# A change to a kernel

A Trainium2 kernel in Tile for eight cores. Each change is traced through the code before it is run; then its result is given, and at the end why.

## The inputs

From the reference program:

~~~python
kernel_name = 'mk_xattn_seq_d2_seqx_r2_433d2f'
~~~

The reference program's inputs, by name, type and shape, before any split over the cores:

~~~text
x: bfloat16 [4, 1024, 512]
ctx_1024: bfloat16 [4, 1024, 512]
L0_xattn_Wq1: bfloat16 [16, 512, 32]
L0_xattn_Wk1: bfloat16 [16, 512, 32]
L0_xattn_Wv1: bfloat16 [16, 512, 32]
L0_xattn_Wq2: bfloat16 [16, 512, 32]
L0_xattn_Wk2: bfloat16 [16, 512, 32]
L0_xattn_Wv2: bfloat16 [16, 512, 32]
L0_xattn_ln1_g: bfloat16 [512]
L0_xattn_ln1_b: bfloat16 [512]
L0_xattn_ln2_g: bfloat16 [512]
L0_xattn_ln2_b: bfloat16 [512]
L0_xattn_ln3_g: bfloat16 [512]
L0_xattn_ln3_b: bfloat16 [512]
L0_xattn_fc1_w: bfloat16 [512, 512]
L0_xattn_fc1_b: bfloat16 [512]
L0_xattn_fc2_w: bfloat16 [512, 512]
L0_xattn_fc2_b: bfloat16 [512]
~~~

## The kernel

This version passes the check below. Parts that the changes do not touch are left out, as marked.

~~~python
import numpy as np
import ml_dtypes
import concourse.bass as bass
import concourse.tile as tile
from concourse import mybir
from concourse.masks import make_identity
from concourse.libnrt import PhysicalAddress, get_dma_mask_from_physical, logical_to_physical_core_id
from concourse.kernels.custom_comms.operand import DstId, remote_transfer
BF = mybir.dt.bfloat16
F32 = mybir.dt.float32
ALU = mybir.AluOpType
ACTF = mybir.ActivationFunctionType
AX = mybir.AxisListType
H, D, DK, S, B = 16, 512, 32, 1024, 4
EPS = 1e-5
NPT = 16
PVLAG = 7
GROUPS = [list(range(8))]
# ... lines 19 to 23 left out
def _consts():
# ... lines 25 to 30 left out
    tkey = np.zeros((3, S), np.float32)
# ... lines 32 to 40 left out
    for cp in range(2):
        for m in range(4):
            tidx2[:, cp * 4 + m] = 256 * m + 2 * p + cp
    tkey[2] = tidx2.T.reshape(-1)
    return diag.astype(ml_dtypes.bfloat16), tidx, tidx2, tkey, tq
def kernel(tc, ins, outs):
    nc = tc.nc
    x, ctx = ins["x"], ins["ctx_1024"]
    W = {k: ins["L0_xattn_" + k] for k in (
        "Wq1", "Wk1", "Wv1", "Wq2", "Wk2", "Wv2", "ln1_g", "ln1_b", "ln2_g", "ln2_b",
# ... lines 51 to 62 left out
    from contextlib import ExitStack
    PE, ACT, DVE, POOL = (mybir.EngineType.PE, mybir.EngineType.Activation,
                          mybir.EngineType.DVE, mybir.EngineType.Pool)
    with ExitStack() as es:
        cp = es.enter_context(tc.tile_pool(name="const", bufs=1))
        big = es.enter_context(tc.tile_pool(name="big", bufs=1))
        stg = es.enter_context(tc.tile_pool(name="stg", bufs=3))
        ptp = es.enter_context(tc.tile_pool(name="pt", bufs=NPT))
        wk = es.enter_context(tc.tile_pool(name="wk", bufs=2))
        sm = es.enter_context(tc.tile_pool(name="sm", bufs=3))
        psp = es.enter_context(tc.tile_pool(name="ps", bufs=1, space=bass.MemoryType.PSUM))
        es.enter_context(tc.manual_schedule(engines={PE, ACT, DVE, POOL}))
        def bank(b, shape, dtype=F32):
            two = int(np.prod(shape[1:])) * (2 if dtype == BF else 4) > 2048
            return psp.tile(shape, dtype, name="bk%d%s" % (b, "w" if two else ""), offset=2048 * b)
        def pair_exchange(moves):
            dsts = [d for d, _ in moves]
            with tc.collective(replica_groups=GROUPS, shared_outs=dsts, sems=2) as cc:
                passed = cc.remote_sem_update_broadcast(cc.sems[1]).ins
                n = 0
                for arm in tc.SwitchCoreId([POOL], n=128):
# ... lines 84 to 87 left out
                    for d, s in moves:
                        cc.remote_dma_fused([remote_transfer(
                            dst_ids=[DstId(rid=pa.rid, pnc=pa.pnc)], dma_engine_mask=mask,
                            remote_sem=cc.sems[0].sem, src=s, dst=d)])
                cc.wait_inc(cc.sems[0], n, acquire=dsts)
                cc.wait_inc(cc.sems[1], passed.remote_sem_inc(), acquire=dsts)
        x_sb = big.tile([128, 8, D], BF, name="x_sb", tag="A")
# ... lines 95 to 98 left out
        def load_half(name, eng, pool, dst=None, which=None):
            t = pool.tile([128, 8, 4, DK], BF, name="wst" if pool is stg else "w_" + name) if dst is None else dst
            wv = W[name].rearrange("(c h) (p j) k -> c p h (j k)", c=2, p=128)
            eng.dma_start(out=t[:].rearrange("p h j k -> p h (j k)") if dst is None else t,
                          in_=wv[bass.ds(par if which is None else which, 1)].squeeze(0))
            return t
        def relayout(dst, src, eng=None):
            (eng or nc.vector).tensor_copy(dst.rearrange("p j (h k) -> p h j k", k=DK), src)
        wk1n = load_half("Wk1", nc.sync, stg)
        wq1n = load_half("Wq1", nc.scalar, stg)
        wv1 = load_half("Wv1", nc.sync, big)
        x0T = cp.tile([128, 4], BF, name="x0T")
        nc.scalar.dma_start(out=x0T[:], in_=x[0, 0].rearrange("(p j) -> p j", p=128))
        diag = cp.tile([128, 2, 128], BF, name="diag")
        nc.scalar.dma_start(out=diag[:], in_=diag_d[bass.ds(par, 1)].squeeze(0).rearrange("p q a i -> p q (a i)"))
        tidx = cp.tile([128, 8], F32, name="tidx")
        nc.scalar.dma_start(out=tidx[:], in_=tidx_d[bass.ds(par, 1)].squeeze(0))
        ctx_sb = big.tile([128, 2, 4, D], BF, name="ctx_sb")
        cv = ctx[0].rearrange("(m p two) d -> two p m d", p=128, two=2)
        for c in range(2):
            nc.sync.dma_start(out=ctx_sb[:, c], in_=cv[c])
        xo = big.tile([128, 4, D], BF, name="xo")
        xov = x[0].rearrange("(m p two) d -> two p m d", p=128, two=2)
        wk2n = load_half("Wk2", nc.sync, stg)
        wv2 = load_half("Wv2", nc.sync, big)
# ... lines 124 to 128 left out
        for nme in ("fc1_w", "fc2_w"):
            t = stg.tile([128, 4, D], BF, name="wst")
            nc.sync.dma_start(out=t[:], in_=W[nme].rearrange("(c p) i -> p c i", p=128))
            fcn.append(t)
        tidx2 = cp.tile([128, 8], F32, name="tidx2")
        nc.sync.dma_start(out=tidx2[:], in_=tidx2_d[:, :])
        cols = cp.tile([128, 5, 4], BF, name="cols")
        for i, (nme, pat) in enumerate((("fc1_b", "(c p) -> p c"), ("ln2_g", "(c p) -> p c"), ("ln2_b", "(c p) -> p c"),
                                        ("ln3_g", "(p c) -> p c"), ("ln3_b", "(p c) -> p c"))):
            nc.sync.dma_start(out=cols[:, i, :], in_=W[nme].rearrange(pat, p=128))
        bc = {}
        for nme in ("ln1_g", "ln1_b", "ln2_g", "ln2_b", "fc2_b", "ln3_g", "ln3_b"):
            t = cp.tile([128, D], BF, name="bc_" + nme)
            nc.sync.dma_start(out=t[:], in_=W[nme][:].partition_broadcast(128))
            bc[nme] = t
        ident = cp.tile([128, 128], BF, name="ident")
        make_identity(nc, ident[:])
        ones = cp.tile([128, 128], BF, name="ones")
        nc.vector.memset(ones[:], 1.0)
        mhalf = cp.tile([128, 1], F32, name="mhalf")
        nc.vector.memset(mhalf[:], -0.5)
        colf = cp.tile([128, 5, 4], F32, name="colf")
        def vcopy(o, i):
            nc.vector.tensor_copy(o, i)
        def acopy(o, i):
            nc.scalar.copy(o, i)
        K1T = big.tile([128, 2, S], BF, name="K1T")
        Q1T = big.tile([128, 2, 2, 512], BF, name="Q1T")
        V1 = big.tile([128, 8, 8, 33], BF, name="V1")
        xT = big.tile([128, 4, S], BF, name="xT", tag="E")
        wk1 = big.tile([128, 4, 256], BF, name="wk1")
        wq1 = big.tile([128, 4, 256], BF, name="wq1")
        wk2 = big.tile([128, 4, 256], BF, name="wk2")
        wq2 = big.tile([128, 4, 512], BF, name="wq2")
        ctxT = big.tile([128, 4, S], BF, name="ctxT")
        V2 = [big.tile([128, 8, 8, 33], BF, name="V2_%d" % i) for i in range(2)]
        lens = cp.tile([128, 2, H], F32, name="lens")
        dnx = [0]
        def dn(shape, dtype=F32):
            dnx[0] ^= 1
            return bank(6 + dnx[0], shape, dtype)
        def qcols(k, qs):
            return xT[:, k, :].rearrange("p (j two i) -> p j two i", two=2, i=64)[:, :, qs, :]
        def projT(dst, w, chunk, rhs_of_k, cpy, b=None):
            ps = dn([128, 512]) if b is None else bank(b, [128, 512])
# ... lines 174 to 176 left out
            cpy(dst, ps[:])
        def k1_half(chunk, half, cpy=vcopy, b=None):
            projT(K1T[:, chunk, half * 512:(half + 1) * 512], wk1, chunk,
                  lambda k: xT[:, k, half * 512:(half + 1) * 512], cpy, b)
        def q1_part(chunk, qs, part, cpy=vcopy, b=None):
            ps = dn([128, 256]) if b is None else bank(b, [128, 256])
# ... lines 183 to 186 left out
            cpy(Q1T[:, qs, chunk, 256 * part:256 * part + 256], ps[:])
        def q1_set(chunk, qs, cpy=vcopy, b=None):
            projT(Q1T[:, qs, chunk, :], wq1, chunk, lambda k: qcols(k, qs), cpy, b)
        def vproj2(dst, w, src, t, cpy=vcopy, b=None):
            ps = dn([128, 2, 256]) if b is None else bank(b, [128, 2, 256])
# ... lines 192 to 195 left out
            cpy(dst[:, t:t + 2, :, 0:32], ps[:].rearrange("p t (h k) -> p t h k", k=32))
        def block_q0(q0, name, n):
            bd = cp.tile([128, n, 4], BF, name="bd_" + name)
            nc.vector.memset(bd[:], 0.0)
            for j in range(4):
                vcopy(bd[32 * j:32 * j + 32, :, j], q0[32 * j:32 * j + 32, :])
# ... lines 202 to 207 left out
        def row0_count(ps, n, m1):
            nz = sm.tile([128, 8, H], F32, name="nz")[:, :, 0:n]
            nc.vector.tensor_scalar(nz, ps[:], 0.0, None, op0=ALU.not_equal)
            if m1 is not None:
                nc.vector.tensor_tensor(nz, nz, m1.unsqueeze(2).broadcast_to([128, 8, n]), op=ALU.mult)
            cnt = sm.tile([128, H], F32, name="cnt")[:, 0:n]
            nc.vector.tensor_reduce(cnt, nz.rearrange("p t h -> p h t"), axis=AX.X, op=ALU.add)
            cntb = sm.tile([128, H], BF, name="cntb")[:, 0:n]
            vcopy(cntb, cnt)
            return cntb
        def allsum(cntb, n, b=None):
            pl = dn([128, n]) if b is None else bank(b, [128, n])
            nc.tensor.matmul(pl[:], ones[:], cntb, start=True, stop=True)
            return pl
        def len_mask(pl, n, tix, ln):
            vcopy(ln, pl[:])
            vm = sm.tile([128, 8, H], F32, name="vm")[:, :, 0:n]
            nc.vector.tensor_tensor(vm, tix[:].unsqueeze(2).broadcast_to([128, 8, n]),
                                    ln.unsqueeze(1).broadcast_to([128, 8, n]), op=ALU.is_lt)
            return vm
        def mask_v(V, vm, h0, n, eng):
            eng.tensor_tensor(V[:, :, h0:h0 + n, :], V[:, :, h0:h0 + n, :],
                              vm.unsqueeze(3).broadcast_to([128, 8, n, 33]), op=ALU.mult)
        nc.gpsimd.memset(V1[:, :, :, 32], 1.0)
        nc.gpsimd.memset(V2[0][:, :, :, 32], 1.0)
        def x_tile(j, cpy):
            ps = bank((6, 7, 4, 5)[j % 4], [128, 4, 128], BF)
            for k in range(4):
                nc.tensor.transpose(ps[:, k, :], x_sb[:, j, k::4], ident[:])
            cpy(xT[:, :, j * 128:(j + 1) * 128], ps[:])
        for j in range(4):
            x_tile(j, acopy if j % 2 else vcopy)
        relayout(wk1[:], wk1n)
        relayout(wq1[:], wq1n)
        for j in range(4, 6):
            x_tile(j, acopy)
        k1_half(0, 0, acopy, 6)
        q1_part(0, 1, 0, vcopy, 7)
        k1_half(1, 0, acopy, 0)
        q1_part(1, 1, 0, vcopy, 1)
        for j in range(6, 8):
            x_tile(j, acopy if j == 6 else vcopy)
        q0ps = bank(5, [128, 2])
        q0 = cp.tile([128, 2], BF, name="q0")
        m0 = cp.tile([128, 4], F32, name="m0")
        def phase1_gen():
            for t in range(0, 8, 2):
                vproj2(V1, wv1, xT, t, vcopy)
                yield
                if t == 2:
# ... lines 258 to 261 left out
                    vcopy(q0[:], q0ps[:])
                    bd1 = block_q0(q0, "q1", 2)
            k1_half(0, 1)
            yield
            k1_half(1, 1)
            yield
            q1_part(0, 0, 0)
            q1_part(1, 0, 0)
            yield
            ps = dn([128, 8, 8])
            row0_energy(ps, lambda ch: K1T[:, ch], bd1, 2)
            cb = row0_count(ps, 8, None)
            yield
            q1_part(0, 1, 1)
            q1_part(1, 1, 1)
            pl = allsum(cb, 8)
            vm = len_mask(pl, 8, tidx, lens[:, 0, 0:8])
            for h0 in (0, 4):
                mask_v(V1, vm[:, :, h0:h0 + 4], h0, 4, nc.vector)
            yield
            q1_part(0, 0, 1)
            q1_part(1, 0, 1)
            yield
            for k in range(4):
                ps = dn([128, S], BF)
                for j in range(8):
                    nc.tensor.transpose(ps[:, j * 128:(j + 1) * 128], ctx_sb[:, j // 4, j % 4, k::4], ident[:])
                (acopy if k % 2 else vcopy)(ctxT[:, k, :], ps[:])
                if k == 1:
                    relayout(wk2[:], wk2n)
                if k == 3:
                    relayout(wq2[:], wq2n[:])
                    vcopy(colf[:], cols[:])
                yield
            for ch in range(2):
                for half in range(2):
                    projT(K2T[0][:, ch, half * 512:(half + 1) * 512], wk2, ch,
                          lambda k: ctxT[:, k, half * 512:(half + 1) * 512], acopy if half else vcopy)
                    yield
            for t in range(0, 8, 2):
                vproj2(V2[0], wv2, ctxT, t, vcopy)
                yield
            yield
            pair_exchange([(K2T[1], K2T[0]), (V2[1][:], V2[0][:])])
            yield
        fT = [big.tile([128, 4, D], BF, name="fT%d" % n) for n in range(2)]
        def fc_gen():
            for n in range(2):
                for i in range(4):
                    ps = bank(7, [128, 512], BF)
                    for o in range(4):
                        nc.tensor.transpose(ps[:, o * 128:(o + 1) * 128], fcn[n][:, o, i * 128:(i + 1) * 128], ident[:])
                    vcopy(fT[n][:, i, :], ps[:])
                    yield
        def step(g, n=1):
            for _ in range(n):
                if next(g, "end") == "end":
                    return False
            return True
        K2all = big.tile([128, 2, 2, S], BF, name="K2all", tag="A")
        K2T = [K2all[:, i] for i in range(2)]
        z1 = big.tile([128, 4, D], F32, name="z1", tag="C")
        zo = big.tile([128, 4, 256], F32, name="zo")
        zx = big.tile([128, 4, 256], BF, name="zx")
        zr = [big.tile([128, 2, 256], BF, name="zr%d" % i) for i in range(2)]
        Dall = big.tile([128, 2, 4, H], F32, name="Dall")
        pend = []
        pvt = {}
        def burst1(qs, m, ch, js):
            d = 64 if js[0] == 2 * m + 1 else 0
            n = 128 * len(js)
            tiles = [bank(2 * p, [128, 2, 512]) for p in range(2)]
            for i, j in enumerate(js):
# ... lines 335 to 340 left out
            for p in range(2):
# ... lines 342 to 344 left out
                nc.scalar.activation(pt[:, :, d:n], tiles[p][:, :, d:n], ACTF.Exp, scale=SCALE)
                if d:
                    nc.gpsimd.tensor_tensor(pt[:, :, 64:192], pt[:, :, 64:192],
                                            diag[:, qs].unsqueeze(1).broadcast_to([128, 2, 128]), op=ALU.mult)
                pts.append(pt)
            pend.append((qs, m, ch, js, pts))
        units = []
        for qs, m in ((1, 0), (1, 1), (0, 0), (0, 1), (1, 2), (1, 3), (0, 2), (0, 3)):
            for ch in range(2):
                if m < 2:
                    units.append((qs, m, ch, [1, 0] if m == 0 else [3, 2, 0, 1]))
                else:
                    units.append((qs, m, ch, [0, 1, 2, 3]))
                    units.append((qs, m, ch, [5, 4] if m == 2 else [7, 6, 4, 5]))
        def add_own(m, z1):
            cs = bass.ds(co, 256)
            nc.vector.scalar_tensor_tensor(z1[:, m, cs], zo[:, m, :], m0[:, m:m + 1], xo[:, m, cs],
                                           op0=ALU.mult, op1=ALU.add)
        def add_recv(m, z1):
            cs = bass.ds(cn, 256)
            nc.vector.scalar_tensor_tensor(z1[:, m, cs], zr[m // 2][:, m % 2, :], m0[:, m:m + 1], xo[:, m, cs],
                                           op0=ALU.mult, op1=ALU.add)
        co = nc.snap(par * 256)
        cn = nc.snap(npar * 256)
        def pv1(qs, m, ch, js, pts):
            first, last = js[0] in (0, 1, 3), js[0] == 2 * m + 1
            if ch == 0 and first:
                pvt[0] = bank(4 + m % 2, [128, 8, 33])
            pv = pvt[0]
            for r in range(4):
                for i, j in enumerate(js):
                    nc.tensor.matmul(pv[:, 4 * ch + r, :], pts[r // 2][:, r % 2, i * 128:(i + 1) * 128],
                                     V1[:, j, 4 * ch + r, :], start=(ch == 0 and r == 0 and first and i == 0),
                                     stop=(last and i == len(js) - 1), skip_group_check=True)
            if ch == 1 and last:
                dv = Dall[:, 0, m, 8 * qs:8 * qs + 8]
                vcopy(dv, pv[:, :, 32])
                ri = sm.tile([128, 8], F32, name="ri")
                nc.vector.reciprocal(ri[:], dv)
                nc.vector.tensor_tensor((zx if qs else zo)[:, m, :].rearrange("p (h k) -> p h k", k=32),
                                        pv[:, :, 0:32], ri[:].unsqueeze(2).broadcast_to([128, 8, 32]), op=ALU.mult)
                if qs == 0:
                    add_own(m, z1)
        def ln_stats(y):
            st = sm.tile([128, 6], F32, name="st")
            nc.vector.bn_stats(st[:], y)
            mv = sm.tile([128, 2], F32, name="mv")
            nc.vector.bn_aggr(mv[:], st[:])
            nc.vector.tensor_scalar(mv[:, 1:2], mv[:, 1:2], EPS, None, op0=ALU.add)
            rs = sm.tile([128, 1], F32, name="rs")
            nc.gpsimd.tensor_tensor(rs[:], mv[:, 1:2], mhalf[:], op=ALU.pow)
            return mv, rs
        def ln_apply(o, y, mv, rs, g, b):
            nc.vector.scalar_tensor_tensor(y, y, mv[:, 0:1], g, op0=ALU.subtract, op1=ALU.mult)
            nc.vector.scalar_tensor_tensor(o, y, rs[:], b, op0=ALU.mult, op1=ALU.add)
        def gain_bias(o, xh, g, b, eng):
            t = wk.tile([128, D], F32, name="gb")
            eng.tensor_tensor(t[:], xh[:], g, op=ALU.mult)
            eng.tensor_tensor(o[:], t[:], b, op=ALU.add)
        def transpose4(src_bf, strided, b):
            ps = bank(b, [128, 512], BF)
            for k in range(4):
                s = src_bf[:, k::4] if strided else src_bf[:, k * 128:(k + 1) * 128]
                nc.tensor.transpose(ps[:, k * 128:(k + 1) * 128], s, ident[:])
            return ps
        def evac_gb(ps, ig, name, engs):
            xt = wk.tile([128, 4, 128], BF, name=name)
            for k in range(4):
                src = ps[:, k * 128:(k + 1) * 128]
                if engs[k] == "A":
                    nc.scalar.activation(xt[:, k, :], src, ACTF.Identity, scale=colf[:, ig, k:k + 1],
                                         bias=colf[:, ig + 1, k:k + 1])
                else:
                    nc.vector.tensor_scalar(xt[:, k, :], src, colf[:, ig, k:k + 1], colf[:, ig + 1, k:k + 1],
                                            op0=ALU.mult, op1=ALU.add)
            return xt
        x1b = big.tile([128, 4, D], BF, name="x1b")
        mine = cp.tile([128, 8], BF, name="mine")
        m1o = cp.tile([128, 4], F32, name="m1o")
        Q2T = big.tile([128, 4, 512], BF, name="Q2T")
        def ln1(m, zt=None):
# ... lines 426 to 457 stand in the diff
            q02 = cp.tile([128, 2, 2], BF, name="q02")
            q0v = sel[:, 0, 4:8].rearrange("p (a c) -> p a c", a=2)
            vcopy(q02[:, 0, :], q0v[:, bass.ds(par, 1)].squeeze(1))
            vcopy(q02[:, 1, :], q0v[:, bass.ds(npar, 1)].squeeze(1))
            bd2 = block_q0(q02[:].rearrange("p a c -> p (a c)"), "q2", 4)
# ... lines 463 to 485 stand in the diff
            t = bank(2 * (scr[0] % 3), shape)
            scr[0] += 1
            return t
        z2s = {}
        pv2t = [None]
        def burst2(m, ch, half, mid):
            tiles = [next_sc([128, 2, 4, 128]) for _ in range(2)]
            kt = k2ch(ch)
            for tt in range(4):
                t = half * 4 + tt
                for r in range(4):
                    nc.tensor.matmul(tiles[r // 2][:, r % 2, tt, :], kt[32 * r:32 * r + 32, t * 128:(t + 1) * 128],
                                     Q2T[32 * r:32 * r + 32, ch, m * 128:(m + 1) * 128], start=True, stop=True)
            pts = []
            for p in range(2):
                pt = ptp.tile([128, 2, 4, 128], BF, name="pt")
                nc.scalar.activation(pt[:], tiles[p][:], ACTF.Exp, scale=SCALE)
                pts.append(pt)
                if p == 0:
                    for f in mid:
                        f()
            pend.append((m, ch, half, pts))
        def pv2(m, ch, half, pts):
            if ch % 2 == 0 and half == 0:
                pv2t[0] = bank(6, [128, 8, 33])
            pv = pv2t[0]
            for r in range(4):
                for tt in range(4):
                    t = half * 4 + tt
                    hh = 4 * (ch % 2) + r
                    nc.tensor.matmul(pv[:, hh, :], pts[r // 2][:, r % 2, tt, :], V2[ch // 2][:, t, hh, :],
                                     start=(hh == 0 and t == 0), stop=(t == 7), skip_group_check=True)
            if ch % 2 == 1 and half == 1:
                oc = ch // 2
                if oc == 0:
                    z2s[m] = wk.tile([128, D], F32, name="z2")
# ... lines 522 to 559 stand in the diff
                for i in range(4):
                    nc.tensor.matmul(ps[:, o * 128:(o + 1) * 128], fT[0][:, i, o * 128:(o + 1) * 128], xt[:, i, :],
# ... lines 562 to 625 stand in the diff
            dfl = Dall[:].rearrange("p a m h -> p (a m h)")
            nc.vector.tensor_scalar(lo[:], dfl, SAFE_LO, None, op0=ALU.is_ge)
# ... lines 628 to 633 stand in the diff
            bads = cp.tile([128, 8, 2], BF, name="bads")
            with tc.collective(replica_groups=GROUPS, shared_outs=[bads[:]], sems=1) as cc:
                (recv,) = cc.sems
# ... lines 637 to 643 stand in the diff
            nc.vector.tensor_reduce(fm[:], fps[:], axis=AX.X, op=ALU.max)
# ... lines 645 to 650 stand in the diff
            step(bg, 2 if sl < 6 else 1)
            while len(pend) > (LAG1 if sl < 10 else max(2, 16 - sl)):
                pv1(*pend.pop(0))
            if sl == 8:
                nc.vector.tensor_reduce(m0[:], xo[:], axis=AX.X, op=ALU.max, apply_absolute_value=True)
                nc.vector.tensor_scalar(m0[:], m0[:], 0.0, None, op0=ALU.is_gt)
            if sl == 9:
                pair_exchange([(zr[0][:], zx[:, 0:2])])
            if sl == 18:
                pair_exchange([(zr[1][:], zx[:, 2:4])])
            if 12 <= sl < 16:
                nc.gpsimd.tensor_scalar(bb[:, sl - 12, :], bc["fc2_b"][:], m0[:, sl - 12:sl - 11], None, op0=ALU.mult)
            if sl in (13, 15, 22):
# ... lines 664 to 707 stand in the diff
                nc.tensor.matmul(ps[:, half * 512:(half + 1) * 512], qt, kt[:, half * 512:(half + 1) * 512],
                                 start=True, stop=True)
            nc.vector.tensor_scalar(pen[:], tkey[:], lim, -3e38, op0=ALU.is_gt, op1=ALU.mult)
            if mrow is None:
                nc.vector.tensor_tensor(e[:], ps[:], pen[:], op=ALU.add)
            else:
                nc.vector.tensor_tensor(e[:], ps[:], mrow[:], op=ALU.mult)
                nc.vector.tensor_tensor(e[:], e[:], pen[:], op=ALU.add)
            nm = sm.tile([128, 1], F32, name="nm")
            nc.vector.tensor_reduce(nm[:], e[:], axis=AX.X, op=ALU.max, negate=True)
            nc.vector.tensor_scalar(nm[:], nm[:], float(SCALE), None, op0=ALU.mult)
            P = ptp.tile([128, S], BF, name="pt")
            den = sm.tile([128, 1], F32, name="rsum")
            nc.scalar.activation(P[:], e[:], ACTF.Exp, bias=nm[:], scale=SCALE, accum_out=den[:])
            pst = bank(7, [128, S], BF)
            for t in range(8):
                nc.tensor.transpose(pst[:, t * 128:(t + 1) * 128], P[:, t * 128:(t + 1) * 128], ident[:])
            PT = ptp.tile([128, S], BF, name="pt")
            vcopy(PT[:], pst[:])
            po = bank(6, [128, 33])
            for t in range(8):
                nc.tensor.matmul(po[:], PT[:, t * 128:(t + 1) * 128], vt(t), start=(t == 0), stop=(t == 7))
            nc.vector.reciprocal(den[:], den[:])
            nc.vector.tensor_scalar(z, po[:, 0:32], den[:], mk, op0=ALU.mult, op1=ALU.mult)
        flag = nc.values_load(flagi[0:1, 0:1], min_val=0, max_val=128)
        with tc.If(flag > 0):
            lenm = sm.tile([128, 2, H], F32, name="lenm")
            tq = sm.tile([128, 2, 4], F32, name="tq")
            nc.sync.dma_start(out=tq[:], in_=tq_d[bass.ds(par, 1)].squeeze(0))
            tkey = stg.tile([128, S], F32, name="wst")
            pen = stg.tile([128, S], F32, name="wst")
            mrow = stg.tile([128, S], F32, name="wst")
            e = big.tile([128, S], F32, name="e_max", tag="E")
            nc.sync.dma_start(out=tkey[:], in_=tkey_d[bass.ds(par, 1), :].squeeze(0).partition_broadcast(128))
            nc.vector.tensor_scalar(lenm[:, 0, 0:8], lens[:, 0, 0:8], -1.0, None, op0=ALU.add)
            z1s = big.tile([128, 4, D], F32, name="z1", tag="C")
            ga_tags[:] = "CCCC"
            for qs in (1, 0):
                for m in range(4):
                    for h in range(8):
                        ch, r = h // 4, h % 4
                        lim = sm.tile([128, 1], F32, name="nm1")
                        nc.vector.tensor_tensor(lim[:], tq[:, qs, m:m + 1], lenm[:, 0, h:h + 1], op=ALU.min)
                        attn_max(e, pen, Q1T[32 * r:32 * r + 32, qs, ch, m * 128:(m + 1) * 128],
                                 K1T[32 * r:32 * r + 32, ch], lambda t: V1[:, t, h, :], tkey, lim[:], None,
                                 (zx if qs else zo)[:, m, 32 * h:32 * h + 32], 1.0)
                if qs:
                    pair_exchange([(zr[0][:], zx[:, 0:2])])
                    pair_exchange([(zr[1][:], zx[:, 2:4])])
            for m in range(4):
# ... lines 758 to 766 stand in the diff
                dg = wk.tile([128, 128], BF, name="xh")
                nc.vector.tensor_scalar(dg[:], ident[:], m1k[:, t:t + 1], None, op0=ALU.mult)
                nc.tensor.matmul(ps[:, t * 128:(t + 1) * 128], ones[:], dg[:], start=True, stop=True)
            vcopy(mrow[:], ps[:])
            for t in range(0, 8, 2):
                vproj2(V2[0], wv2, ctxT, t, vcopy, 4)
            pair_exchange([(V2[1][:], V2[0][:])])
            for v in V2:
                nc.vector.tensor_tensor(v[:, :, :, 0:32], v[:, :, :, 0:32],
                                        m1k[:].unsqueeze(2).unsqueeze(3).broadcast_to([128, 8, 8, 32]), op=ALU.mult)
            nc.sync.dma_start(out=tkey[:], in_=tkey_d[2, :].partition_broadcast(128))
            nc.vector.tensor_scalar(lenm[:, 1, :], lens[:, 1, :], -1.0, None, op0=ALU.add)
            for m in range(4):
                z2s[m] = wk.tile([128, D], F32, name="z2")
                for oc in range(2):
                    zz = wk.tile([128, 8, 32], F32, name="zz")
                    for h in range(8):
                        ch, r = 2 * oc + h // 4, h % 4
                        attn_max(e, pen, Q2T[32 * r:32 * r + 32, ch, m * 128:(m + 1) * 128],
# ... lines 786 to 792 stand in the diff
~~~

## The check

Each version is built for the chip and then run in the instruction-level simulator with its race detector on. The run must end, and the outputs must be finite and agree with the reference within bounds. A version can fail by a data race, a semaphore race, a deadlock, NaN or inf, wrong values, a read of memory that it has not written, or a refusal by the build. The simulator fills memory that was never written with NaN and refuses most reads of bytes that still belong to an earlier tile. Tile gives a tile its slot at its first write; tiles of one tag take their slots in the order in which the code first writes them, while other ready work may be reordered; a deadlock over slots is found when the kernel is built. The race detector takes semaphore waits and drains, with what follows from them, as order. Queue order serves between TensorE's matmuls and transposes, except in the row-tile case below; on another engine it does not order a compute instruction's write after an earlier compute instruction's read, whatever the distance. It also counts as data races, when nothing orders them, two engines on one PSUM bank and 32-partition quadrant, reads included; two matmuls from different row tiles of one tiling mode into one bank and quadrant; and two Pool instructions in which different Q7 cores both read or both write the same 16 partitions, the cores being counted from each operand's start partition. A wait on an engine's compute instruction covers its earlier compute instructions. Most reads of SBUF or PSUM bytes last written under another tensor's name are refused, padding included.

## Change 1, to the kernel above

~~~diff
--- before.py
+++ after.py
@@ -426,32 +426,37 @@
             zt = z1 if zt is None else zt
             mv, rs = ln_stats(zt[:, m, :])
             ln_apply(x1b[:, m, :], zt[:, m, :], mv, rs, bc["ln1_g"][:], bc["ln1_b"][:])
-            nc.vector.tensor_reduce(m1o[:, m:m + 1], x1b[:, m, :], axis=AX.X, op=ALU.max, apply_absolute_value=True)
-        def q2(m):
+        def q2a(m):
             ps = transpose4(x1b[:, m, :], True, 7)
             xt = wk.tile([128, 4, 128], BF, name="xt")
-            acopy(xt[:], ps[:].rearrange("p (k t) -> p k t", k=4))
+            vcopy(xt[:], ps[:].rearrange("p (k t) -> p k t", k=4))
+            return xt
+        def q2b(m, xt, cpy):
             ps = bank(6, [128, 512])
             for ch in range(4):
                 for k in range(4):
                     nc.tensor.matmul(ps[:, ch * 128:(ch + 1) * 128], wq2[:, k, 128 * ch:128 * ch + 128], xt[:, k, :],
                                      start=(k == 0), stop=(k == 3))
-            vcopy(Q2T[:, :, m * 128:(m + 1) * 128], ps[:].rearrange("p (c t) -> p c t", c=4))
+            cpy(Q2T[:, :, m * 128:(m + 1) * 128], ps[:].rearrange("p (c t) -> p c t", c=4))
+        def find_m1():
+            nc.vector.tensor_reduce(m1o[:], x1b[:], axis=AX.X, op=ALU.max, apply_absolute_value=True)
+            nc.vector.tensor_scalar(m1o[:], m1o[:], 0.0, None, op0=ALU.is_gt)
         def k2ch(ch):
             return K2T[ch // 2][:, ch % 2]
-        extra = cp.tile([128, H], F32, name="extra")
         bb = cp.tile([128, 4, D], BF, name="bb")
         every = cp.tile([128, 8, 8], BF, name="every")
         m1k = cp.tile([128, 8], F32, name="m1k")
-        def share_row0():
-            nc.vector.tensor_scalar(m1o[:], m1o[:], 0.0, None, op0=ALU.is_gt)
-            vcopy(mine[:, 0:4], m1o[:])
+        def share_row0(with_m1):
+            if with_m1:
+                vcopy(mine[:, 0:4], m1o[:])
+            else:
+                nc.vector.memset(mine[:, 0:4], 1.0)
             vcopy(mine[:, 4:8], Q2T[:, :, 0])
             with tc.collective(replica_groups=GROUPS, shared_outs=[every[:]], sems=1) as cc:
                 (recv,) = cc.sems
                 inc = cc.remote_dma_broadcast_einops(every[:], mine[:], remote_sem=recv, repeat="R p f -> S p R f")
                 cc.wait_inc(recv, inc, acquire=[every[:]])
-        def cross_mask_gen():
+        def cross_lens_gen(with_m1):
             sel = cp.tile([128, 2, 8], BF, name="sel")
             vcopy(sel[:], every[:].rearrange("p (b c) f -> p b c f", c=2)[:, bass.ds(bat, 1)].squeeze(1))
             vcopy(m1k[:].rearrange("p (c m) -> p c m", c=2), sel[:, :, 0:4])
@@ -463,23 +468,13 @@
             yield
             ps = bank(7, [128, 8, H])
             row0_energy(ps, k2ch, bd2, 4)
-            cb = row0_count(ps, H, m1k[:])
+            cb = row0_count(ps, H, m1k[:] if with_m1 else None)
             yield
             pl = allsum(cb, H, 7)
             vm2 = len_mask(pl, H, tidx2, lens[:, 1, :])
-            kv = sm.tile([128, 8, H], F32, name="kv")
-            nc.vector.tensor_tensor(kv[:], vm2, m1k[:].unsqueeze(2).broadcast_to([128, 8, H]), op=ALU.mult)
-            for g, eng in ((0, nc.vector), (1, nc.gpsimd), (2, nc.vector), (3, nc.gpsimd)):
-                mask_v(V2[g // 2], kv[:, :, 4 * g:4 * g + 4], 4 * (g % 2), 4, eng)
-            ex = sm.tile([128, 8, H], F32, name="ex")
-            nc.vector.tensor_tensor(ex[:], vm2, kv[:], op=ALU.subtract)
-            exc = sm.tile([128, H], F32, name="exc")
-            nc.vector.tensor_reduce(exc[:], ex[:].rearrange("p t h -> p h t"), axis=AX.X, op=ALU.add)
-            excb = sm.tile([128, H], BF, name="excb")
-            vcopy(excb[:], exc[:])
-            yield
-            pse = allsum(excb[:], H, 7)
-            vcopy(extra[:], pse[:])
+            if not with_m1:
+                for g, eng in ((0, nc.vector), (1, nc.gpsimd), (2, nc.vector), (3, nc.gpsimd)):
+                    mask_v(V2[g // 2], vm2[:, :, 4 * g:4 * g + 4], 4 * (g % 2), 4, eng)
             yield
         scr = [0]
         def next_sc(shape):
@@ -522,38 +517,43 @@
                 po = wk.tile([128, 8, 33], F32, name="po")
                 vcopy(po[:], pv[:])
                 dsl = Dall[:, 1, m, 8 * oc:8 * oc + 8]
-                nc.vector.tensor_tensor(dsl, po[:, :, 32], extra[:, 8 * oc:8 * oc + 8], op=ALU.add)
+                vcopy(dsl, po[:, :, 32])
                 ri = sm.tile([128, 8], F32, name="ri2")
                 nc.vector.reciprocal(ri[:], dsl)
-                nc.vector.tensor_scalar(ri[:], ri[:], m1o[:, m:m + 1], None, op0=ALU.mult)
                 zz = wk.tile([128, 8, 32], F32, name="zz")
                 nc.vector.tensor_tensor(zz[:], po[:, :, 0:32], ri[:].unsqueeze(2).broadcast_to([128, 8, 32]), op=ALU.mult)
                 add2(m, oc, zz[:].rearrange("p h k -> p (h k)"))
-                if oc == 1:
-                    chains.append(post(m))
-                    if m == 3:
-                        chains.append(flag_gen())
         def add2(m, oc, zz):
             cs = bass.ds(cn if oc else co, 256)
             nc.vector.tensor_tensor(z2s[m][:, cs], zz, x1b[:, m, cs], op=ALU.add)
-        chains = []
         mids = []
         ga_tags = ["E", "C", "E", "C"]
-        def post(m):
-            tail = m == 3
-            reng = nc.vector if tail else nc.gpsimd
-            z2 = z2s[m]
-            mv, rs = ln_stats(z2[:])
-            xh = wk.tile([128, D], BF, name="xh")
-            nc.vector.tensor_scalar(xh[:], z2[:], mv[:, 0:1], rs[:], op0=ALU.subtract, op1=ALU.mult)
-            if not tail:
-                yield
-                yield
+        def norm(y, name):
+            mv, rs = ln_stats(y)
+            xh = wk.tile([128, D], BF, name=name)
+            nc.vector.tensor_scalar(xh[:], y, mv[:, 0:1], rs[:], op0=ALU.subtract, op1=ALU.mult)
+            return xh
+        def gather(ob, m, c0, n, tag):
+            ga = big.tile([128, 8, n], BF, name="ga%d" % n, tag=tag)
+            with tc.collective(replica_groups=GROUPS, shared_outs=[ga[:]], sems=1) as cc:
+                (recv,) = cc.sems
+                inc = cc.remote_dma_broadcast_einops(ga[:], ob, remote_sem=recv, repeat="R p f -> S p R f")
+                cc.wait_inc(recv, inc, acquire=[ga[:]])
+            ov = out.rearrange("b (m p c) d -> m p b c d", p=128, c=2)[m]
+            gv = ga[:].rearrange("p (b c) d -> p b c d", c=2)
+            if n == D:
+                nc.sync.dma_start(out=ov, in_=gv)
+            else:
+                nc.sync.dma_start(out=ov[:, :, 0, c0:c0 + n], in_=gv[:, :, 0])
+                nc.scalar.dma_start(out=ov[:, :, 1, c0:c0 + n], in_=gv[:, :, 1])
+        def post(m, fast):
+            xh = norm(z2s[m][:], "xh")
+            yield "N2"
             ps = transpose4(xh, False, 7)
-            xt = evac_gb(ps, 1, "xt", "AVAV" if tail else "VVVV")
+            xt = evac_gb(ps, 1, "xt", "AVAV" if fast else "VVVV")
             x2b = wk.tile([128, D], BF, name="x2b")
-            gain_bias(x2b, xh, bc["ln2_g"][:], bb[:, m, :], reng)
-            yield
+            gain_bias(x2b, xh, bc["ln2_g"][:], bb[:, m, :], nc.gpsimd)
+            yield "T1"
             ps = bank(7, [128, 512])
             hT = wk.tile([128, 4, 128], BF, name="hT")
             for o in range(4):
@@ -562,64 +562,84 @@
                                      start=(i == 0), stop=(i == 3))
             for o in range(4):
                 src = ps[:, o * 128:(o + 1) * 128]
-                if tail and o % 2 == 0:
+                if fast and o % 2 == 0:
                     nc.scalar.activation(hT[:, o, :], src, ACTF.Relu, bias=colf[:, 0, o:o + 1])
                 else:
                     nc.vector.tensor_scalar(hT[:, o, :], src, colf[:, 0, o:o + 1], 0.0, op0=ALU.add, op1=ALU.max)
-            yield
+            yield "F1"
             ps2 = bank(7, [128, 512])
             for o in range(4):
                 nc.tensor.matmul(ps2[:], hT[:, o, :], fT[1][:, o, :], start=(o == 0), stop=(o == 3))
             y3 = wk.tile([128, D], F32, name="y3")
             nc.vector.scalar_tensor_tensor(y3[:], ps2[:], m0[:, m:m + 1], x2b[:], op0=ALU.mult, op1=ALU.add)
-            mv, rs = ln_stats(y3[:])
-            xh = wk.tile([128, D], BF, name="xh")
-            nc.vector.tensor_scalar(xh[:], y3[:], mv[:, 0:1], rs[:], op0=ALU.subtract, op1=ALU.mult)
-            if not tail:
-                yield
-                yield
+            xh = norm(y3[:], "xh")
+            yield "F2"
             ps = transpose4(xh, True, 7)
-            xt3 = evac_gb(ps, 3, "xt3", "AVAV" if tail else "VVVV")
+            xt3 = evac_gb(ps, 3, "xt3", "AVAV" if fast else "VVVV")
             x3 = wk.tile([128, D], BF, name="x3")
             gain_bias(x3, xh, bc["ln3_g"][:], bc["ln3_b"][:], nc.gpsimd)
-            yield
+            yield "T3"
             s1 = next_sc([128, S])
-            nm = sm.tile([128, 1], F32, name="nm")
+            nm = sm.tile([128, 2], F32, name="nm")
+            pr = wk.tile([128, S], BF, name="pr")
+            rsum = sm.tile([128, 2], F32, name="rsum")
             for half in range(2):
+                hs = slice(half * 512, half * 512 + 512)
                 for k in range(4):
-                    nc.tensor.matmul(s1[:, half * 512:(half + 1) * 512], xt3[:, k, :],
-                                     ctxT[:, k, half * 512:(half + 1) * 512], start=(k == 0), stop=(k == 3))
-            pr = wk.tile([128, S], BF, name="pr")
-            rsum = sm.tile([128, 1], F32, name="rsum")
-            nc.vector.tensor_reduce(nm[:], s1[:], axis=AX.X, op=ALU.max, negate=True)
-            mids.append(lambda: nc.scalar.activation(pr[:], s1[:], ACTF.Exp, bias=nm[:], accum_out=rsum[:]))
-            yield
-            if not tail:
-                yield
-            pst = bank(7, [128, S], BF)
-            for t in range(8):
-                nc.tensor.transpose(pst[:, t * 128:(t + 1) * 128], pr[:, t * 128:(t + 1) * 128], ident[:])
+                    nc.tensor.matmul(s1[:, hs], xt3[:, k, :], ctxT[:, k, hs], start=(k == 0), stop=(k == 3))
+                if fast:
+                    nc.vector.tensor_reduce(nm[:, half:half + 1], s1[:, hs], axis=AX.X, op=ALU.max, negate=True)
+            if fast:
+                nc.vector.tensor_tensor(nm[:, 0:1], nm[:, 0:1], nm[:, 1:2], op=ALU.min)
+                for half in range(2):
+                    hs = slice(half * 512, half * 512 + 512)
+                    nc.scalar.activation(pr[:, hs], s1[:, hs], ACTF.Exp, bias=nm[:, 0:1],
+                                         accum_out=rsum[:, half:half + 1])
+                nc.vector.tensor_tensor(rsum[:, 0:1], rsum[:, 0:1], rsum[:, 1:2], op=ALU.add)
+            else:
+                nc.vector.tensor_reduce(nm[:, 0:1], s1[:], axis=AX.X, op=ALU.max, negate=True)
+                mids.append(lambda: nc.scalar.activation(pr[:], s1[:], ACTF.Exp, bias=nm[:, 0:1],
+                                                         accum_out=rsum[:, 0:1]))
+            yield "S"
             pT = wk.tile([128, S], BF, name="pT")
-            vcopy(pT[:], pst[:])
-            yield
+            if fast:
+                for half in range(2):
+                    pst = bank(6 + half, [128, 512], BF)
+                    for t in range(4):
+                        c = half * 512 + t * 128
+                        nc.tensor.transpose(pst[:, t * 128:(t + 1) * 128], pr[:, c:c + 128], ident[:])
+                    (acopy if half else vcopy)(pT[:, half * 512:half * 512 + 512], pst[:])
+            else:
+                pst = bank(7, [128, S], BF)
+                for t in range(8):
+                    nc.tensor.transpose(pst[:, t * 128:(t + 1) * 128], pr[:, t * 128:(t + 1) * 128], ident[:])
+                vcopy(pT[:], pst[:])
+            rr = sm.tile([128, 1], F32, name="rr")
+            nc.vector.reciprocal(rr[:], rsum[:, 0:1])
+            yield "PT"
+            ob = wk.tile([128, D], BF, name="ob")
+            if fast:
+                for c in range(2):
+                    cs = slice(c * 256, c * 256 + 256)
+                    ps3 = bank(2 * c, [128, 256])
+                    for t in range(8):
+                        nc.tensor.matmul(ps3[:], pT[:, t * 128:(t + 1) * 128], ctx_sb[:, t // 4, t % 4, cs],
+                                         start=(t == 0), stop=(t == 7))
+                    oh = wk.tile([128, 256], BF, name="oh")
+                    nc.vector.scalar_tensor_tensor(oh[:], ps3[:], rr[:], x3[:, cs], op0=ALU.mult, op1=ALU.add)
+                    gather(oh[:], m, c * 256, 256, "E" if c else "C")
+                yield "V"
+                return
             ps3 = bank(7, [128, 512])
             for t in range(8):
+                if t == 4:
+                    yield "Va"
                 nc.tensor.matmul(ps3[:], pT[:, t * 128:(t + 1) * 128], ctx_sb[:, t // 4, t % 4, :],
                                  start=(t == 0), stop=(t == 7))
-            rr = sm.tile([128, 1], F32, name="rr")
-            nc.vector.reciprocal(rr[:], rsum[:])
-            ob = wk.tile([128, D], BF, name="ob")
             nc.vector.scalar_tensor_tensor(ob[:], ps3[:], rr[:], x3[:], op0=ALU.mult, op1=ALU.add)
-            if not tail:
-                yield
-            ga = big.tile([128, 8, D], BF, name="ga", tag=ga_tags[m])
-            with tc.collective(replica_groups=GROUPS, shared_outs=[ga[:]], sems=1) as cc:
-                (recv,) = cc.sems
-                inc = cc.remote_dma_broadcast_einops(ga[:], ob[:], remote_sem=recv, repeat="R p f -> S p R f")
-                cc.wait_inc(recv, inc, acquire=[ga[:]])
-            nc.sync.dma_start(out=out.rearrange("b (m p c) d -> m p b c d", p=128, c=2)[m],
-                              in_=ga[:].rearrange("p (b c) d -> p b c d", c=2))
-            yield
+            yield "Vb"
+            gather(ob[:], m, 0, D, ga_tags[m])
+            yield "G"
         flagi = cp.tile([128, 1], mybir.dt.int32, name="flagi")
         def flag_gen():
             lo = sm.tile([128, 128], F32, name="lo")
@@ -628,6 +648,9 @@
             nc.vector.scalar_tensor_tensor(lo[:], dfl, SAFE_HI, lo[:], op0=ALU.is_le, op1=ALU.mult)
             okm = sm.tile([128, 1], F32, name="okm")
             nc.vector.tensor_reduce(okm[:], lo[:], axis=AX.X, op=ALU.min)
+            okm1 = sm.tile([128, 1], F32, name="okm1")
+            nc.vector.tensor_reduce(okm1[:], m1o[:], axis=AX.X, op=ALU.min)
+            nc.vector.tensor_tensor(okm[:], okm[:], okm1[:], op=ALU.mult)
             bad = cp.tile([128, 2], BF, name="bad")
             nc.vector.tensor_scalar(bad[:], okm[:].broadcast_to([128, 2]), 0.5, None, op0=ALU.is_lt)
             yield
@@ -637,7 +660,6 @@
                 inc = cc.remote_dma_broadcast_einops(bads[:], bad[:], remote_sem=recv, repeat="R p f -> S p R f")
                 cc.wait_inc(recv, inc, acquire=[bads[:]])
             yield
-            yield
             fps = bank(6, [128, 16])
             nc.tensor.matmul(fps[:], ones[:], bads[:].rearrange("p r f -> p (r f)"), start=True, stop=True)
             fm = sm.tile([128, 1], F32, name="fm")
@@ -645,6 +667,7 @@
             vcopy(flagi[:], fm[:])
             yield
         bg = phase1_gen()
+        lensg = cross_lens_gen(False)
         LAG1 = 6
         for sl, u in enumerate(units):
             burst1(*u)
@@ -664,44 +687,75 @@
                 m = {13: 0, 15: 1, 22: 2}[sl]
                 add_recv(m, z1)
                 ln1(m)
+            if sl in (15, 17):
+                xt_ = q2a((sl - 15) // 2)
             if sl in (16, 18):
-                q2((sl - 16) // 2)
+                q2b((sl - 16) // 2, xt_, acopy)
+            if sl == 19:
+                share_row0(False)
+            if sl > 20:
+                step(lensg)
         while step(bg):
             pass
         while pend:
             pv1(*pend.pop(0))
         add_recv(3, z1)
         ln1(3)
-        def bubble_gen():
-            share_row0()
-            yield
-            q2(2)
-            yield
-            q2(3)
-            yield
-            yield from fcg
-            yield from cross_mask_gen()
+        def early_gen():
+            yield from lensg
+            xt = q2a(2)
+            yield
+            q2b(2, xt, vcopy)
+            yield
+            xt = q2a(3)
+            yield
+            q2b(3, xt, vcopy)
+            yield
             for m in range(4):
                 nc.gpsimd.tensor_tensor(bb[:, m, :], bb[:, m, :], bc["ln2_b"][:], op=ALU.add)
-        fcg = fc_gen()
-        bg = bubble_gen()
+            yield from fc_gen()
+            find_m1()
+        bg = early_gen()
+        plan = {}
+        for m, slots in enumerate(((9, 11, 12, 13, 15, 16, 18, 19, 20, 21), (17, 19, 21, 22, 24, 25, 27, 30, 31, 32),
+                                   (25, 27, 28, 29))):
+            for st in slots:
+                plan.setdefault(st, []).insert(0, m)
+        chain = [post(m, False) for m in range(3)] + [post(3, True)]
         for sl in range(32):
             mid, mids = mids, []
             burst2(sl // 8, (sl % 8) // 2, sl % 2, mid)
-            step(bg, 2 if sl < 6 else 1)
-            lag = PVLAG if sl < 10 else max(1, PVLAG - (sl - 9))
+            step(bg)
+            lag = 2 if sl >= 5 else 7
             while len(pend) > lag:
                 pv2(*pend.pop(0))
-            chains = [c for c in chains if step(c)]
-        while step(bg):
-            pass
+            for m in plan.get(sl, ()):
+                step(chain[m])
+        step(bg)
         while pend:
             pv2(*pend.pop(0))
-        while chains:
-            for f in mids:
-                f()
-            mids = []
-            chains = [c for c in chains if step(c)]
+        def run(m, n=1):
+            step(chain[m], n)
+            while mids:
+                mids.pop(0)()
+        fl = flag_gen()
+        run(3)
+        run(1)
+        run(2)
+        run(2)
+        run(3)
+        run(3)
+        run(2)
+        run(3)
+        step(fl)
+        run(2, 2)
+        step(fl)
+        run(3)
+        run(2)
+        run(3)
+        step(fl)
+        run(3)
+        run(3)
         def attn_max(e, pen, qt, kt, vt, tkey, lim, mrow, z, mk):
             ps = bank(0, [128, S])
             for half in range(2):
@@ -758,9 +812,10 @@
                 add_own(m, z1s)
                 add_recv(m, z1s)
                 ln1(m, z1s)
-                q2(m)
-            share_row0()
-            for _ in cross_mask_gen():
+                q2b(m, q2a(m), vcopy)
+            find_m1()
+            share_row0(True)
+            for _ in cross_lens_gen(True):
                 pass
             ps = bank(0, [128, S])
             for t in range(8):
@@ -786,7 +841,7 @@
                                  k2ch(ch)[32 * r:32 * r + 32], lambda t: V2[oc][:, t, h, :], tkey,
                                  lenm[:, 1, 8 * oc + h:8 * oc + h + 1], mrow, zz[:, h, :], m1o[:, m:m + 1])
                     add2(m, oc, zz[:].rearrange("p h k -> p (h k)"))
-                g = post(m)
+                g = post(m, False)
                 while step(g):
                     while mids:
                         mids.pop(0)()
~~~

### Trace

1. The hunks in order.
 - `ln1` loses its `m1o` reduce. `q2` splits into `q2a` (bank 7, tag `xt`) and `q2b` (bank 6, `Q2T`). `find_m1` is new. `share_row0(with_m1)` may write ones into `mine`.
 - `cross_lens_gen` drops `kv`, `ex` and `extra`, and masks `V2` with `vm2`.
 - `pv2` drops `extra` and `m1o`. `norm`, `gather` (`ga512`/`ga256`, tags C and E) and `post(m, fast)` are new or rewritten.
 - `flag_gen` folds in `m1o`. The first loop gets `q2a`, `q2b`, `share_row0` and `lensg` steps. The second loop gets `early_gen`, `plan` and a hand-written tail. The fallback calls are renamed.

2. First loop counts. `units` holds 4·2 + 4·4 = 24 entries, so sl runs 0..23. Printed `phase1_gen` yields: 4+2+1+1+1+1+4+4+4+1+1 = 24. Steps are 2 per sl for sl 0..5, then 1, so the `K2T`/`V2` exchange is issued at sl 17 at the latest. `step(lensg)` runs at 21, 22 and 23. Does `row0_energy` at 22 read `K2T[1]` before it arrives? No: `acquire=dsts` at sl 17 precedes it.

3. `share_row0(False)` at sl 19 reads `Q2T[:, :, 0]`. `ln1(0)` is at 13, `q2a(0)` at 15, `q2b(0)` at 16. The column is written. `mine[:, 0:4]` comes from the memset, so `m1o` is not read there.

4. `lensg` has three printed yields: after `bd2`, after `cb`, after the masks. Three steps put the masks at sl 23, and `yield from lensg` in `early_gen` then simply ends. The first `pv2` comes later, so `V2` is masked first. Masking `V2[0]` follows its remote send as a write after a read of a tracked tile, with the engine masks in the same form as before.

5. `early_gen`: sl 0 `q2a(2)`, 1 `q2b(2)`, 2 `q2a(3)`, 3 `q2b(3)`, 4..11 the eight `fc_gen` steps, 12 `find_m1` and the end. `q2b` uses bank 6; can it meet `pv2`'s bank 6? With lag 7 while sl<5, `pend` reaches 5 and nothing pops; at sl 5 `pend` is 6 and four bursts pop. `q2b(3)` is over at 3. `Q2T` for m=2 is needed at sl 16.

6. `pv2` timing: from sl 5 two bursts remain pending. Burst 7 pops at sl 9, burst 15 at 17, burst 23 at 25. The plan starts m0 at 9, m1 at 17, m2 at 25, after the pops of that same slot, so `z2s[m]` is complete. m3 starts after the drain.

7. Step totals. Non-fast `post` yields N2, T1, F1, F2, T3, S, PT, Va, Vb, G: ten.
 - m0 has ten slots, 9..21.
 - m1 has ten, but slot 32 is outside `range(32)`: nine run, to Vb at 31, and `run(1)` gives G.
 - m2 has four (to F2); `run(2)` ×3, `run(2, 2)` and `run(2)` add T3, S, PT, Va, Vb, G.
 - m3 fast yields N2, T1, F1, F2, T3, S, PT, V: eight, and `run(3)` occurs eight times.
 
 Every chain reaches its gather.

8. Bank 7 stays open between Va and Vb, where any other `bk7` tile would form a slot cycle. m0: Va at 19, Vb at 20. `plan[19]` is [1, 0] through `insert(0, m)`, so m1's T1 precedes Va; `bg` ended at 12; `plan[20]` is [0]. m1: Va at 30, Vb at 31, nothing else in either list. m2: `run(2, 2)` is consecutive, and `mids` is empty. `pv2` meanwhile uses bank 6 and bursts use 0..5. No cycle.

9. Live ranges of `wk` tags, two buffers each.
 - `xh`: m0 9–11 and 13–15, m1 17–19 and 22–24, m2 25–27, m2 again 29–T3, m3 N2–T1; at most two, and m3's F2 copy comes after m2's T3.
 - `x3`: m0 15–20, m1 24–31, m2 tail T3–Vb, m3 after Vb.
 - `pT`: m0 18–20, m1 27–31, m2 until Vb before m3's PT.
 - `z2`: the third is written near sl 21, m0's was read at 9; the fourth near 29, m1's was read at 17.
 - `xt`, `x2b`, `hT`, `pr`, `xt3`: one live at a time.
 - `ob` in fast is created and never written, so takes no slot.
 
 No slot deadlock.

10. `mids`: m0's S at 16, exp in burst 17 at p==0, PT at 18. m1's S at 25, exp at 26, PT at 27. m2's S sits inside `run`, which empties the list. `s1` takes the third pair and the burst takes the other two; the exp precedes the reuse in sl 18.

11. `big` tags. E: `xT`, `ga512` m0, `ga512` m2, `ga256` c=1. C: `z1`, `ga512` m1, `ga256` c=0. First writes occur in that order, each after the earlier output DMA can finish. `ga512` is 8·512·2 = 8192 B, equal to `z1` and `xT` per partition, so no growth. `oh` adds 1 KiB, and tiles are removed elsewhere.

12. `gather` for n=256: `ov[:, :, 0, c0:c0 + n]` is p, b, 256; `gv[:, :, 0]` likewise. The sync and scalar DMAs write disjoint c. Halves c0=0 and 256 cover D.

13. Fast S: `nm` holds negated maxima, and `min` gives minus the larger. Each exp half has its own `accum_out` column, and the sum goes to column 0. Half 0's DVE read is in a different bank from half 1's matmuls. "AVAV" puts ScalarE and VectorE on bank 7; the Trainium skill says reads by two engines in one bank and quadrant collide, and the tile dependencies serialise them, being one tile.

14. Fast PT uses banks 6 and 7. The flag's `fps` on bank 6 is emitted before it and evacuated by `fm`. `ps3` on narrow banks 0 and 2 follows wide tiles; would that overlap `s1`? PT needs the exps, which finish `s1`, and the offsets are fixed, as with `vproj2(..., 4)` after `bk4w`.

15. Values. With `m1k` all ones, old `kv` equals `vm2` and `extra` is 0, so the new denominator agrees. A zero row of `x1b` makes `okm1` 0 and raises the flag. `find_m1` at sl 12 follows all four `ln1`, and `m1o` is [128,4] from [128,4,512] over X. The fallback calls `find_m1` before `share_row0(True)`, and reprojects `V2[0]` before use.

16. Flag: three steps for three yields, so `flagi` is written before `values_load`. `Dall` is complete after the drain. Collectives occur in one order on every core, so Pool's waits are symmetric.

17. Weighing: no fault was followed to a failure. The riskiest access is the bank 7 accumulation kept open across "Va"; `plan` ordering with `insert(0, m)` and the end of `bg` at sl 12 close it. Residual risk lies in the omitted builder behaviour for the extra collective and the never-written `ob`. The forecast is a pass.

Verdict before the run: it passes the check (chance of passing: 82 in 100).

### Result

The version passed the check.

## Why change 1 passed

A near version deadlocked:

~~~text
concourse.bass_interp.DeadlockException: Deadlock detected!
Tile bk7_3200 (needed by I-3201, InstMatmult from kernel.py::408) is waiting for a slot of tag 'offset=14336 bytes=2048 bufs=1 align_bytes=32' of pool 'ps' (bufs=1); all of that tag's slots are held by bk7_3195.
If the tiles on a line above must be live at the same time, raise bufs= for their tag or give some of them another tag.
If tiles on the same bytes must be live at the same time, give one of them other bytes, for example with offset= or a larger ring window.
Core 0, ins I-3202, InstMatmult from kernel.py::408 deadlocked waiting for instruction I-3201, InstMatmult from kernel.py::408 to start in instruction I-3202
[cut]
~~~

From that version to this one:

~~~diff
--- before.py
+++ after.py
@@ -540,6 +540,11 @@
                 inc = cc.remote_dma_broadcast_einops(ga[:], ob, remote_sem=recv, repeat="R p f -> S p R f")
                 cc.wait_inc(recv, inc, acquire=[ga[:]])
-            nc.sync.dma_start(out=out.rearrange("b (m p c) d -> m p b c d", p=128, c=2)[m][:, :, :, c0:c0 + n],
-                              in_=ga[:].rearrange("p (b c) d -> p b c d", c=2))
+            ov = out.rearrange("b (m p c) d -> m p b c d", p=128, c=2)[m]
+            gv = ga[:].rearrange("p (b c) d -> p b c d", c=2)
+            if n == D:
+                nc.sync.dma_start(out=ov, in_=gv)
+            else:
+                nc.sync.dma_start(out=ov[:, :, 0, c0:c0 + n], in_=gv[:, :, 0])
+                nc.scalar.dma_start(out=ov[:, :, 1, c0:c0 + n], in_=gv[:, :, 1])
         def post(m, fast):
             xh = norm(z2s[m][:], "xh")
@@ -623,5 +628,5 @@
                     oh = wk.tile([128, 256], BF, name="oh")
                     nc.vector.scalar_tensor_tensor(oh[:], ps3[:], rr[:], x3[:, cs], op0=ALU.mult, op1=ALU.add)
-                    gather(oh[:], m, c * 256, 256, "A" if c else "C")
+                    gather(oh[:], m, c * 256, 256, "E" if c else "C")
                 yield "V"
                 return
@@ -713,8 +718,8 @@
         bg = early_gen()
         plan = {}
-        for m, slots in enumerate(((9, 11, 12, 13, 15, 16, 18, 19, 20, 21), (17, 19, 21, 22, 24, 25, 29, 30, 31, 32),
+        for m, slots in enumerate(((9, 11, 12, 13, 15, 16, 18, 19, 20, 21), (17, 19, 21, 22, 24, 25, 27, 30, 31, 32),
                                    (25, 27, 28, 29))):
             for st in slots:
-                plan.setdefault(st, []).append(m)
+                plan.setdefault(st, []).insert(0, m)
         chain = [post(m, False) for m in range(3)] + [post(3, True)]
         for sl in range(32):
~~~

The weak place is `yield "Va"` in `post`. It stops after four of eight matmuls into `ps3 = bank(7, [128, 512])`, so bank 7's only slot stays held until the step to "Vb".

Stepped by `plan`, tile m=0 reaches "Va" at sl 19 and "Vb" at sl 20. Tile m=1 takes its second step, to "T1", at sl 19 too, and that step calls `transpose4(xh, False, 7)`.

`plan.setdefault(st, []).insert(0, m)` makes the list for 19 `[1, 0]`. The transposes therefore take and release bank 7 before m=0 opens its sum. `early_gen`, whose `fc_gen` also uses bank 7, ends at sl 12. For m=1 the pair is sl 30 and 31, with no other tile listed; for m=2 it is `run(2, 2)`.

The near version had `.append(m)`, giving `[0, 1]`. Its m=1 transposes then stood on TensorE before m=0's last four matmuls, and the slot is released only after those and the VectorE read of `ps3` that follows them. The message shows this shape: `bk7_3200` waits for a slot held by `bk7_3195`, with bufs=1. Line 408 is the transpose in `transpose4`, and in the near version's order the only bank 7 tile left open before such a call is m=0's `ps3` at sl 19, so those are m=1's transpose tile and m=0's `ps3`.

The rule, from the code and message: with a one-buffer bank and PE under `manual_schedule`, a new tile's first write on PE cannot precede PE's last access of the live one. Moving 29 to 27 is not needed for this.

On a chip. No chip run of this version is shown, and a pass in the simulator leaves that open.

The trace in hindsight. The forecast was right, and step 8 decided it: it names the `[1, 0]` order at 19 and the end of `bg` at 12, and both recount correctly.

Step 16's "so Pool's waits are symmetric" does not cover `cc.wait_inc`: by default it executes nothing on Pool; later accesses of the `acquire=` buffers wait.

Step 11 stops tag E at `ga256` and leaves out the fallback's `e_max` on E and second `z1` on C; its listed sizes are right. The yield counts in steps 2 and 7 hold: 24, ten, nine plus one, eight `run(3)`.

The result settles step 17's doubts about the extra collective and the unwritten `ob`, for build and simulator.

To carry over. When a generator yields inside a PSUM accumulation on a one-buffer bank, list every step run before it resumes, in issue order within each slot, and check that none takes the same bank.
